# A change to a kernel

A Trainium2 kernel in raw Bass. Each change is traced through the code before it is run; then its result is given, and at the end why.

## The inputs

From the reference program:

~~~python
kernel_name = 'mk_macaron_d1_jaxref_r8_663ae5'
_drawn_inputs = setup_inputs
def setup_inputs(seed: int=0):
    np.random.seed(seed)
    _w = jnp.asarray
    def _L0_attn_setup():
        import jax, jax.numpy as jnp
        import numpy as np
        import math
        DIM_EMB = 128
        DIM_QK = 128
        DIM_V = 128
        NORM_FACT = 1.0 / math.sqrt(DIM_EMB)
        key = jax.random.key(seed)
        k0, k1, k2, k3 = jax.random.split(key, 4)
        x = jax.random.normal(k0, (4, 512, DIM_EMB), dtype=jnp.float32)
        s = 1.0 / math.sqrt(DIM_EMB)
        Wq = jax.random.uniform(k1, (DIM_QK, DIM_EMB), jnp.float32, -s, s)
        Wk = jax.random.uniform(k2, (DIM_QK, DIM_EMB), jnp.float32, -s, s)
        Wv = jax.random.uniform(k3, (DIM_V, DIM_EMB), jnp.float32, -s, s)
        return {'x': x, 'Wq': Wq, 'Wk': Wk, 'Wv': Wv}
    _L0_attn_in = _L0_attn_setup()
    def _L0_ffn_setup():
        import jax, jax.numpy as jnp
        import numpy as np
        TOP_K = 8
        key = jax.random.key(seed)
        ks = jax.random.split(key, 6)
        B, S, D, F, E = (2, 128, 128, 64, 64)
        x = jax.random.normal(ks[0], (B, S, D), dtype=jnp.float32)
        centroids = jax.random.normal(ks[1], (E, D), dtype=jnp.float32) * 0.05
        expert_biases = jnp.zeros((E,), dtype=jnp.float32)
        Ws_up = jax.random.normal(ks[2], (D, F), dtype=jnp.float32) / np.sqrt(D)
        Ws_down = jax.random.normal(ks[3], (F, D), dtype=jnp.float32) / np.sqrt(F)
        W_up = jax.random.normal(ks[4], (E, D, F), dtype=jnp.float32) / np.sqrt(D)
        W_down = jax.random.normal(ks[5], (E, F, D), dtype=jnp.float32) / np.sqrt(F)
        return {'x': x, 'centroids': centroids, 'expert_biases': expert_biases, 'Ws_up': Ws_up, 'Ws_down': Ws_down, 'W_up': W_up, 'W_down': W_down}
    _L0_ffn_in = _L0_ffn_setup()
    _d = {'L0_attn_x': _L0_attn_in['x'], 'L0_attn_Wq': _L0_attn_in['Wq'], 'L0_attn_Wk': _L0_attn_in['Wk'], 'L0_attn_Wv': _L0_attn_in['Wv'], 'L0_ffn_centroids': _L0_ffn_in['centroids'], 'L0_ffn_expert_biases': _L0_ffn_in['expert_biases'], 'L0_ffn_Ws_up': _L0_ffn_in['Ws_up'], 'L0_ffn_Ws_down': _L0_ffn_in['Ws_down'], 'L0_ffn_W_up': _L0_ffn_in['W_up'], 'L0_ffn_W_down': _L0_ffn_in['W_down']}
    _x0 = _d['L0_attn_x']
    _d['L0_attn_x'] = jax.random.normal(jax.random.fold_in(jax.random.key(seed), 1), (1, 2048, 128), dtype=_x0.dtype)
    del _x0
    return _d
def setup_inputs(seed=0):
    import zlib
    import numpy as np
    out = dict(_drawn_inputs(seed))
    spreads = {'L0_ffn_expert_biases': (0.0, 0.1)}
    factors = {}
    for name, (base, spread) in spreads.items():
        noise = np.random.default_rng([zlib.crc32(name.encode()), seed]).standard_normal(out[name].shape)
        drawn = base * np.exp(spread * noise) if base else spread * noise
        out[name] = jnp.asarray(drawn.astype(out[name].dtype))
    for name, factor in factors.items():
        out[name] = (out[name] * factor).astype(out[name].dtype)
    return out
~~~

## The kernel

This version passes the check below. Parts that the changes do not touch are left out, as marked.

~~~python
import itertools
from contextlib import ExitStack
import concourse.bass as bass
from concourse import mybir
F32 = mybir.dt.float32
F32R = mybir.dt.float32r
ALU = mybir.AluOpType
ACT = mybir.ActivationFunctionType
AX = mybir.AxisListType.X
P = 128
CH = 512
TPC = CH // P
EPS = 1e-5
TOP = 8
LAG = 4
NG, NGP = 3, 5
NH = 4
NB = 6
EARLY = 6
STORE = 30
GT = 2
PRE = 6
FIRST = 12
LEADS = (4, 2)
WARM = 5
T_XT, T_AFF = 12, 13
SHARE = (0, 0, 1, 7)
LOWEST = -3.4e38
TINY = 1e-15
def macaron_kernel(nc, x_d, wup_d, wdn_d, wsup_d, wsdn_d, cent_d, bias_d, wq_d, wk_d, wv_d, gates_d, out_d):
    T, D = x_d.shape
    E = cent_d.shape[1]
    F = wsup_d.shape[1]
    assert D == P and 2 * F == P and 2 * E == P and T % CH == 0
    NT = T // P
    NCH = T // CH
    PAIRS = E // 2
    UNITS = PAIRS + 1
    NQ = NT // GT
    GW = GT * P
    KB = T // CH
    NORM = 1.0 / float(D) ** 0.5
    NR = 14
    WP = 8
    PW = E * F // WP
    x_v = x_d.rearrange("(c p t) d -> p c t d", p=P, t=TPC)
    out_v = out_d.rearrange("(c p t) d -> p c t d", p=P, t=TPC)
    with ExitStack() as ctx:
        def sb(name, shape, dt=F32, stack=ctx):
            return stack.enter_context(nc.sbuf_tensor(name, shape, dt))
        def sem(name):
            return ctx.enter_context(nc.semaphore(name))
# ... lines 53 to 70 left out
        SM = E + F + 2 * D
# ... lines 72 to 79 left out
        LOADED = E + F + D
        cwT = sb("cwT", [P, CH], F32R)
        stat = sb("stat", [P, 2, TPC, 6])
        mv = sb("mv", [P, 2, TPC, 2])
        rs = sb("rs", [P, 2, 4, TPC])
        rec = sb("rec", [P, TPC, E])
        sil = sb("sil", [P, TPC, E])
        rest = sb("rest", [P, TPC, E])
        top = sb("top", [P, TPC, TOP])
        wsum = sb("wsum", [P, 2, TPC])
# ... lines 90 to 102 left out
        xnT, xn = [xnT_a, xnT_b], [xn_a, xn_b]
        biased, aff = [biased_a, biased_b], [aff_a, aff_b]
# ... lines 105 to 111 left out
        bank = [ctx.enter_context(nc.psum_tensor(f"bank{i}", [P, CH], F32)) for i in range(4)]
        lrow = ctx.enter_context(nc.psum_tensor("lrow", [P, 4 * CH], F32))
# ... lines 114 to 116 left out
        mp, mq = bank[2], bank[3]
# ... lines 118 to 131 left out
        s_gates, s_gout = sem("gates_copied"), sem("gates_stored")
# ... lines 133 to 137 left out
        s_dve = sem("dve_step")
        p_st, p_rs, p_xn, p_xT, p_hi, p_lo = (sem("p_" + n) for n in ("stats", "rstd", "xn", "xT", "hi", "lo"))
        p_aff, p_affs, p_bias, p_max, p_sil, p_top, p_w, p_inv, p_cw, p_cwT, p_cwr = (
            sem("p_" + n) for n in ("aff", "aff_read", "biased", "max", "sil", "top", "w", "inv", "cw", "cwT", "cwT_read"))
        z_y, z_yT, z_x = (sem("z_" + n) for n in ("y", "yT", "x"))
        e_y, e_yT, e_x, e_st, e_rs, e_xn, e_xT, e_hi, e_lo = (
            sem("e_" + n) for n in ("y", "yT", "x", "stats", "rstd", "xn", "xT", "hi", "lo"))
        e_pr, e_prhi, e_prlo = sem("e_proj"), sem("e_proj_hi"), sem("e_proj_lo")
        e_vhi, e_v = sem("e_value_hi"), sem("e_value_lo")
# ... lines 147 to 151 left out
        def chunk(parts, c):
            return [a[:, c * CH:(c + 1) * CH] for a in parts]
        def proj_bank(c):
            return bank[0][:, :] if c == NCH - 1 else mq[:, :]
        def values(c, h):
            return v[h][:, c * TPC:(c + 1) * TPC, :]
        def early_unit(u, n):
            return n % NCH == 0 and 1 <= u <= EARLY
        def nth_gated(u, n):
            return n * PAIRS + u
        def nth_spread(u, n):
            return n // NCH * EARLY + u - 1
        def landed(u, n):
            slot, last = (nth_gated(u, n) - 1) % NB, nth_gated(u, n) - 1
            return sum(not early_unit(w % PAIRS + 1, w // PAIRS) for w in range(slot, last + 1, NB))
        def slot_of(u, n):
            return (nth_gated(u, n) - 1) % NB
        def on_pool(U):
            n, u = divmod(U, UNITS)
            return u % 3 != 0 and (u < UNITS - 1 or n % NCH < NCH - 1)
        def lows(U, pool):
            return sum(on_pool(w) == pool for w in range(U + 1))
        def wait_low(eng, U):
            pool = on_pool(U)
            eng.wait_ge(s_glop if pool else s_glo, lows(U, pool))
        def flat(t):
            return t[:, :, :].rearrange("p t d -> p (t d)")
        def gated_at(U):
            if on_pool(U):
                return gated[:, (lows(U, True) - 1) % NG, :]
            return hid[U % NH]
        def low_part(eng, U):
            m = P if U % UNITS else F
            eng.wait_ge(s_ghi, U + 1)
            return eng.tensor_tensor(gpart[1][0:m, U % NGP, :], gated_at(U)[0:m, :],
                                     gpart[0][0:m, U % NGP, :].bitcast(F32), ALU.subtract)
        def wait_hid_free(eng, U):
            if on_pool(U):
                eng.wait_ge(s_gated, nth_gated(U % UNITS, U // UNITS))
            else:
                wait_low(eng, U)
        def piece(k, part):
            w = (wup[part], flat(wdn[part]))[k % 2]
            return w[:, (k // 2) * PW:(k // 2 + 1) * PW]
        block = ctx.enter_context(nc.Block())
        @block.sync
        def _(sp):
            def load_x(c):
                sp.dma_start(x[:, c * TPC:(c + 1) * TPC, :], x_v[:, c, :, :]).then_inc(s_x[c], 16)
# ... lines 201 to 204 left out
            def load_piece(k):
                if k >= NR:
                    sp.wait_ge(s_w, k - NR + 1)
                src = (wup_d, wdn_d)[k % 2][:, (k // 2) * PW:(k // 2 + 1) * PW]
                sp.dma_start(raw[:, k % NR, :], src).then_inc(s_raw[k % NR], 16)
# ... lines 210 to 213 left out
            def store_gates(n):
                sp.wait_ge(s_gates, n + 1)
                sp.dma_start(gates_d[n], gates[:, :]).then_inc(s_gout, 16)
            for n in range(2 * NCH):
# ... lines 218 to 240 left out
            sp.dma_start(out_v[:, NCH - 1, 0:GT, :], x[:, NT - TPC:NT - GT, :]).then_inc(s_out, 16)
            sp.wait_ge(s_out, 16 * (NCH + 1))
        @block.gpsimd
        def _(pool):
            steps = [0]
            def link(ins):
                steps[0] += 1
                ins.then_inc(s_pool, 1)
                pool.wait_ge(s_pool, steps[0])
            def rstd(k, n, stats, done):
                pool.wait_ge(stats, n + 1)
                ve, y = (rs[:, k, i, :] for i in range(2))
                link(nc.gpsimd.tensor_scalar(ve, mv[:, k, :, 1], EPS, None, ALU.add))
                nc.gpsimd.tensor_tensor(y, ve, mhalf[:, :], ALU.pow).then_inc(done, 1)
            def piece_lo(k):
                pool.wait_ge(s_whi, k + 1)
                nc.gpsimd.tensor_tensor(piece(k, 1), raw[:, k % NR, :], piece(k, 0).bitcast(F32), ALU.subtract).then_inc(s_w, 1)
            def weights(n):
                pool.wait_ge(p_sil, n + 1)
                pool.wait_ge(p_top, n + 1)
                link(nc.gpsimd.tensor_tensor(rec[:, :, :], rec[:, :, :], sil[:, :, :], ALU.mult))
                nc.gpsimd.tensor_tensor(rec[:, :, :], rec[:, :, :], rest[:, :, :], ALU.mult).then_inc(p_w, 1)
            def normed_weights(n):
                pool.wait_ge(p_inv, n + 1)
                inv = wsum[:, 1, :].unsqueeze(2).to_broadcast([P, TPC, E])
                nc.gpsimd.tensor_tensor(cw2[:, :, 0:E], rec[:, :, :], inv, ALU.mult).then_inc(p_cw, 1)
            def value_parts(c):
                pool.wait_ge(e_xn, TPC * (c + 1))
                nc.gpsimd.tensor_copy(values(c, 0), xn2[:, :, :]).then_inc(e_vhi, 1)
                pool.wait_ge(e_vhi, c + 1)
                nc.gpsimd.tensor_tensor(values(c, 1), xn2[:, :, :], values(c, 0).bitcast(F32), ALU.subtract).then_inc(e_v, 1)
            nc.gpsimd.memset(eps[:, 0:1], EPS).then_inc(s_eps, 1)
            link(nc.gpsimd.memset(ident[:, :], 0.0))
            nc.gpsimd.affine_select(out=ident[:, :], in_=ident[:, :], compare_op=ALU.not_equal, fill=1.0,
                                    base=0, pattern=[[-1, P]], channel_multiplier=1).then_inc(s_id, 1)
            for i, src in enumerate((wq_d, wk_d)):
                nc.gpsimd.dma_start(raw_qk[:, i * D:(i + 1) * D], src).then_inc(s_qk, 16)
            nc.gpsimd.memset(cw2[:, :, E:2 * E], 0.0).then_inc(s_zero, 1)
            link(nc.gpsimd.memset(mhalf[:, :], -0.5))
            for f in range(2):
                for c in range(NCH):
                    n = f * NCH + c
                    if n == NCH:
                        rstd(0, n, p_st, p_rs)
                    if n == 0:
                        for k in range(PRE):
                            piece_lo(k)
                    for u in range(UNITS):
                        if on_pool(n * UNITS + u):
                            low_part(nc.gpsimd, n * UNITS + u).then_inc(s_glop, 1)
                        if n == 0 and u % 2 == 0 and PRE + u // 2 < 2 * WP:
                            piece_lo(PRE + u // 2)
                        if c + 1 < NCH:
                            if u == 3:
                                rstd(0, n + 1, p_st, p_rs)
                            if u == 18:
                                weights(n + 1)
# ... lines 298 to 306 left out
        def _(act):
            def silu_unit(u, n):
                U = n * UNITS + u
                m = P if u else F
                act.wait_ge(s_hid, U + 1)
                dst = hid[U % NH]
                if early_unit(u, n):
                    if nth_gated(u, n) > NB:
                        act.wait_ge(s_gated, nth_gated(u, n) - NB)
                    dst = wide[:, slot_of(u, n), :]
                nc.scalar.activation(dst[0:m, :], hid[U % NH][0:m, :], ACT.Silu).then_inc(s_silu, 1)
            def hi_unit(u, n):
                U = n * UNITS + u
                m = P if u else F
                if u:
                    act.wait_ge(s_gated, nth_gated(u, n))
                else:
                    act.wait_ge(s_silu, U + 1)
                if U >= NGP:
                    act.wait_ge(s_down, U - NGP + 1)
                nc.scalar.copy(gpart[0][0:m, U % NGP, :], gated_at(U)[0:m, :]).then_inc(s_ghi, 1)
            def pro_hi(n):
                act.wait_ge(p_xT, n + 1)
                nc.scalar.copy(xnT[n // NCH][0][:, n % 2, :], mp[:, :]).then_inc(p_hi, 1)
            def pro_sil(n):
                act.wait_ge(p_affs, n)
                nc.scalar.activation(sil[:, :, :], aff[n // NCH][:, :, :], ACT.Silu).then_inc(p_sil, 1)
            def pro_cwT(n):
                act.wait_ge(p_cwT, n + 1)
                if n % NCH == 0:
                    nc.scalar.copy(cwT[:, :], mp[:, :]).then_inc(p_cwr, 1)
                if n:
                    act.wait_ge(s_gout, 16 * n)
                nc.scalar.copy(gates[:, :], mp[0:E, :]).then_inc(s_gates, 1)
            def epi_y(n):
                act.wait_ge(s_down, (n + 1) * UNITS)
                if n:
                    act.wait_ge(e_yT, n)
                nc.scalar.mul(yT[:, :], yacc[n % 2][:, :], 0.5).then_inc(e_y, 1)
            def last_rms():
                nc.scalar.activation(eps[:, 4:5], eps[:, 0:1], ACT.Sqrt)
                act.wait_ge(e_st, NCH)
                nc.scalar.activation(rs[:, 1, 0, :], mv[:, 1, :, 1], ACT.Sqrt, bias=eps[:, 0:1]).then_inc(e_rs, 1)
                nc.scalar.activation(eps[:, 5:6], eps[:, 0:1], ACT.Exp)
            def epi_hi(c):
                act.wait_ge(e_xT, c + 1)
                nc.scalar.copy(chunk(kT, c)[0], mq[:, :]).then_inc(e_hi, 1)
            def epi_proj_hi(c):
                act.wait_ge(e_pr, c + 1)
                nc.scalar.copy(chunk(qT, c)[0], proj_bank(c)).then_inc(e_prhi, 1)
            def turned_hi():
                act.wait_ge(w_T, 1)
                nc.scalar.copy(qT[0][:, 0:2 * D], bank[1][:, 0:2 * D]).then_inc(w_hi, 1)
            def qk_hi():
                act.wait_ge(w_A, 1)
                nc.scalar.copy(wqk[0], bank[1][:, 2 * D:3 * D]).then_inc(w_Ahi, 1)
            def piece_hi(k):
                act.wait_ge(s_raw[k % NR], 16 * (k // NR + 1))
                nc.scalar.copy(piece(k, 0), raw[:, k % NR, :]).then_inc(s_whi, 1)
            def make_sel():
                cols = spread[:, 0:2 * EARLY].bitcast(F32).rearrange("p (i e) -> p i e", e=2)
                nc.scalar.copy(sel[:, :, :, :], cols.unsqueeze(3).to_broadcast([P, EARLY, 2, F])).then_inc(s_sel, 1)
            def first_hi(h):
                act.wait_ge((f_xT, p_xT)[h], 1)
                nc.scalar.copy(xnT[0][0][:, 0, h * GW:(h + 1) * GW], (mp, mq)[h][:, 0:GW]).then_inc((f_hi, p_hi)[h], 1)
            act.dma_start(x[:, 2:TPC, :], x_v[:, 0, GT:TPC, :]).then_inc(s_x0b, 16)
            act.dma_start(rawd[:, :], wsdn_d).then_inc(s_value, 16)
# ... lines 374 to 378 left out
            act.wait_ge(p_st, 1)
            nc.scalar.activation(rs[:, 0, 0, :], mv[:, 0, :, 1], ACT.Sqrt, bias=eps[:, 0:1]).then_inc(p_rs, 1)
            nc.scalar.activation(eps[:, 2:3], eps[:, 0:1], ACT.Sigmoid)
            for f in range(2):
                for c in range(NCH):
                    n = f * NCH + c
                    if c == 0:
                        if f == 0:
# ... lines 387 to 394 left out
                            act.wait_ge(f_bias, 1)
                            nc.scalar.activation(flat(sil), bank[0][:, 0:TPC * E], ACT.Sigmoid).then_inc(p_sil, 1)
                            nc.scalar.activation(eps[:, 3:4], eps[:, 0:1], ACT.Silu)
                            piece_hi(1)
                            silu_unit(0, n)
# ... lines 400 to 407 left out
                    for u in range(UNITS):
# ... lines 409 to 412 left out
                        if c or u > 1 - f:
                            hi_unit(*((u - 1, n) if u else (UNITS - 1, n - 1)))
                        if c + 1 < NCH:
                            if u == 9:
# ... lines 417 to 448 left out
                    def exp_bank(t, j):
                        if j == 0:
                            act.wait_ge(a_mx, t + 1)
                        if t:
                            act.wait_ge(a_t, KB * (t - 1) + j + 1)
                        nc.scalar.activation(prow[:, j * CH:(j + 1) * CH], lrow[:, j * CH:(j + 1) * CH], ACT.Exp,
                                             bias=nmax[:, t % 2:t % 2 + 1], accum_out=psums[:, t, j:j + 1]).then_inc(a_exp, 1)
                    def turn_hi(t, q):
                        act.wait_ge(a_t, 4 * t + q + 1)
                        if t // GT >= 2 and t % GT == 0 and q == 0:
                            act.wait_ge(a_o, t // GT - 1)
                        nc.scalar.copy(pT[0][:, t // GT % 2, 4 * q:4 * q + 4, t % GT * P:(t % GT + 1) * P],
                                       tb[q % 2][:, :].rearrange("p (k n) -> p k n", n=P)).then_inc(a_thi, 1)
                    def o_copy(g):
                        act.wait_ge(a_o, g + 1)
                        if g:
                            act.wait_ge(a_oT, g)
                        nc.scalar.copy(oT[0][:, :], ob[g % 2][:, 0:GW]).then_inc(a_oc, 1)
# ... lines 467 to 489 left out
        def _(dve):
            steps = [0]
            def link(ins):
                steps[0] += 1
                ins.then_inc(s_dve, 1)
                dve.wait_ge(s_dve, steps[0])
            def gate_unit(u, n):
                U = n * UNITS + u
# ... lines 498 to 503 left out
                if early_unit(u, n):
                    dve.wait_ge(s_gate, nth_spread(u, n) + 1)
                    a, b = g, gate[(u + 1) % 2]
                else:
                    dve.wait_ge(s_wide[slot_of(u, n)], 32 * landed(u, n))
                    a, b = hid[U % NH], g
                nc.vector.tensor_tensor(gated_at(U), a, b, ALU.mult).then_inc(s_gated, 1)
            def lo_unit(u, n):
                if not on_pool(n * UNITS + u):
                    low_part(nc.vector, n * UNITS + u).then_inc(s_glo, 1)
            def raw_stats(k, c, tiles):
                for i in tiles:
                    ins = nc.vector.bn_stats(stat[:, k, i, :], x[:, c * TPC + i, :])
                return ins
            def stats(k, c, done, tiles=range(TPC)):
                link(raw_stats(k, c, tiles))
                for i in range(TPC):
                    ins = nc.vector.bn_aggr(mv[:, k, i, :], stat[:, k, i, :])
                ins.then_inc(done, 1)
            def normed(k, n, c, dst, ready, done, tiles=range(TPC)):
                if 0 in tiles:
                    dve.wait_ge(ready, n + 1)
                    ve, y, t, r = (rs[:, k, i, :] for i in range(4))
                    link(nc.vector.tensor_tensor(t, y, ve, ALU.mult))
                    link(nc.vector.scalar_tensor_tensor(out=t, in0=t, scalar=-0.5, in1=y, op0=ALU.mult, op1=ALU.mult))
                    link(nc.vector.scalar_tensor_tensor(out=r, in0=t, scalar=1.5, in1=y, op0=ALU.add, op1=ALU.mult))
                for i in tiles:
                    nc.vector.tensor_scalar(dst[:, i, :], x[:, c * TPC + i, :], mv[:, k, i, 0:1],
                                            rs[:, k, 3, i:i + 1], ALU.subtract, ALU.mult).then_inc(done, 1)
            def last_normed():
                dve.wait_ge(e_rs, NCH)
                link(nc.vector.reciprocal(rs[:, 1, 3, :], rs[:, 1, 0, :]))
                for i in range(TPC):
                    nc.vector.tensor_scalar(xn2[:, i, :], x[:, NT - TPC + i, :], mv[:, 1, i, 0:1],
                                            rs[:, 1, 3, i:i + 1], ALU.subtract, ALU.mult).then_inc(e_xn, 1)
            def pro_lo(n):
                dve.wait_ge(p_hi, n + 1)
                hi, lo = (a[:, n % 2, :] for a in xnT[n // NCH])
                nc.vector.tensor_tensor(lo, mp[:, :], hi.bitcast(F32), ALU.subtract).then_inc(p_lo, 1)
            def bc(ap):
                return ap.unsqueeze(1).to_broadcast([P, TPC, E])
            def pro_aff(n, step):
                f = n // NCH
                ps = mp[:, 0:TPC * E].rearrange("p (t e) -> p t e", e=E)
                if step == 0:
                    dve.wait_ge(p_aff, n + 1)
                    link(nc.vector.tensor_scalar(rec[:, :, :], ps, 0.0, 2 * TINY, ALU.is_ge, ALU.mult))
                    nc.vector.scalar_tensor_tensor(out=aff[f][:, :, :], in0=ps, scalar=TINY, in1=rec[:, :, :],
                                                   op0=ALU.subtract, op1=ALU.add).then_inc(p_affs, 1)
                else:
                    nc.vector.tensor_tensor(biased[f][:, :, :], ps, bc(bias[:, :]), ALU.add).then_inc(p_bias, 1)
            def pro_top(n, step):
                b = biased[n // NCH]
                if step == 0:
                    dve.wait_ge(p_affs, n)
                    nc.vector.reciprocal(rec[:, :, :], aff[n // NCH][:, :, :])
                if step == 1:
                    dve.wait_ge(p_bias, n)
                    for i in range(TPC):
                        ins = nc.vector.max(top[:, i, :], b[:, i, :])
                    ins.then_inc(p_max, 1)
                if step == 2:
                    dve.wait_ge(p_max, n + 1)
                    for i in range(TPC):
                        ins = nc.vector.match_replace(rest[:, i, :], top[:, i, :], b[:, i, :], LOWEST)
                    link(ins)
                    nc.vector.tensor_tensor(rest[:, :, :], rest[:, :, :], b[:, :, :], ALU.not_equal).then_inc(p_top, 1)
            def first_normed():
                dve.wait_ge(p_rs, 1)
                link(nc.vector.reciprocal(rs[:, 0, 3, :], rs[:, 0, 0, :]))
                for i in range(TPC):
                    nc.vector.tensor_scalar(xn[0][:, i, :], x[:, i, :], mv[:, 0, i, 0:1],
                                            rs[:, 0, 3, i:i + 1], ALU.subtract, ALU.mult).then_inc(p_xn, 1)
            def first_lo(h):
                dve.wait_ge((f_hi, p_hi)[h], 1)
                hi, lo = (a[:, 0, h * GW:(h + 1) * GW] for a in xnT[0])
                nc.vector.tensor_tensor(lo, (mp, mq)[h][:, 0:GW], hi.bitcast(F32), ALU.subtract).then_inc((f_lo, p_lo)[h], 1)
            def first_top():
                b = biased[0]
                dve.wait_ge(s_bias, 16)
                dve.wait_ge(p_aff, 1)
                nc.vector.tensor_tensor(b[:, :, :], bank[0][:, 0:TPC * E].rearrange("p (t e) -> p t e", e=E),
                                        bc(bias[:, :]), ALU.add).then_inc(f_bias, 1)
                dve.wait_ge(f_bias, 1)
                for i in range(TPC):
                    ins = nc.vector.max(top[:, i, :], b[:, i, :])
                ins.then_inc(p_max, 1)
                dve.wait_ge(p_max, 1)
                for i in range(TPC):
                    ins = nc.vector.match_replace(rest[:, i, :], top[:, i, :], b[:, i, :], LOWEST)
                ins.then_inc(p_top, 1)
            def first_chosen():
                dve.wait_ge(p_sil, 1)
                dve.wait_ge(p_top, 1)
                nc.vector.scalar_tensor_tensor(out=rec[:, :, :], in0=rest[:, :, :], scalar=LOWEST, in1=sil[:, :, :],
                                               op0=ALU.is_equal, op1=ALU.mult).then_inc(p_w, 1)
            def chosen(n):
                dve.wait_ge(p_sil, n + 1)
                dve.wait_ge(p_top, n + 1)
                link(nc.vector.tensor_tensor(rec[:, :, :], rec[:, :, :], sil[:, :, :], ALU.mult))
                nc.vector.tensor_tensor(rec[:, :, :], rec[:, :, :], rest[:, :, :], ALU.mult).then_inc(p_w, 1)
            def first_weights(n):
                pro_sum(n)
                dve.wait_ge(p_inv, n + 1)
                inv = wsum[:, 1, :].unsqueeze(2).to_broadcast([P, TPC, E])
                few = 2 * EARLY
                nc.vector.tensor_tensor(rest[:, :, 0:few].bitcast(F32R), rec[:, :, 0:few], inv[:, :, 0:few], ALU.mult)
                link(nc.vector.tensor_tensor(cw2[:, :, 0:E], rec[:, :, :], inv, ALU.mult))
                nc.vector.tensor_tensor(cw2[:, :, E:E + few], cw2[:, :, 0:few], rest[:, :, 0:few], ALU.subtract).then_inc(p_cw, 1)
            def pro_sum(n):
                dve.wait_ge(p_w, n + 1)
                link(nc.vector.tensor_reduce(wsum[:, 0, :], rec[:, :, :], AX, ALU.add))
                link(nc.vector.tensor_scalar(wsum[:, 0, :], wsum[:, 0, :], 1e-8, None, ALU.add))
                nc.vector.reciprocal(wsum[:, 1, :], wsum[:, 0, :]).then_inc(p_inv, 1)
            def epi_x(n, c):
                dve.wait_ge(e_yT, n + 1)
                nc.vector.tensor_tensor(x[:, c * TPC:(c + 1) * TPC, :], x[:, c * TPC:(c + 1) * TPC, :],
                                        mq[:, :].rearrange("p (t d) -> p t d", d=D), ALU.add).then_inc(e_x, 1)
            def epi_lo(c):
                dve.wait_ge(e_hi, c + 1)
                hi, lo = chunk(kT, c)
                nc.vector.tensor_tensor(lo, mq[:, :], hi.bitcast(F32), ALU.subtract).then_inc(e_lo, 1)
            def epi_proj_lo(c):
                dve.wait_ge(e_prhi, c + 1)
                hi, lo = chunk(qT, c)
                nc.vector.tensor_tensor(lo, proj_bank(c), hi.bitcast(F32), ALU.subtract).then_inc(e_prlo, 1)
            def turned_lo():
                dve.wait_ge(w_hi, 1)
                nc.vector.tensor_tensor(qT[1][:, 0:2 * D], bank[1][:, 0:2 * D], qT[0][:, 0:2 * D].bitcast(F32), ALU.subtract).then_inc(w_lo, 1)
            def qk_lo():
                dve.wait_ge(w_Ahi, 1)
                nc.vector.tensor_tensor(wqk[1], bank[1][:, 2 * D:3 * D], wqk[0].bitcast(F32), ALU.subtract).then_inc(w_Alo, 1)
            def epi_stats(c):
                dve.wait_ge(e_x, c + 1)
                stats(1, c, e_st)
            def max_bank(t, j):
                dve.wait_ge(a_l, KB * t + j + 1)
                return nc.vector.reduce_max(pmax[:, j:j + 1], lrow[:, j * CH:(j + 1) * CH], AX)
            def row_max(t):
                if t >= 2:
                    dve.wait_ge(a_exp, KB * (t - 1))
                nc.vector.tensor_reduce(nmax[:, t % 2:t % 2 + 1], pmax[:, :], AX, ALU.max, negate=True).then_inc(a_mx, 1)
            dve.wait_ge(s_x[0], 16)
            raw_stats(0, 0, (0, 1))
            dve.wait_ge(s_x0b, 16)
            stats(0, 0, p_st, (2, 3))
            dve.wait_ge(s_id, 1)
            nc.vector.tensor_tensor(spread[:, :], ident[:, 0:E], ident[:, E:2 * E], ALU.add).then_inc(s_spread, 1)
            for f in range(2):
                for c in range(NCH):
                    n = f * NCH + c
                    if c == 0:
                        if f == 0:
                            first_normed()
                            def small_lo(k, parts, whole, lo, hi):
                                dve.wait_ge(s_wh, k + 1)
                                nc.vector.tensor_tensor(parts[1][:, lo:hi], whole[:, lo:hi], parts[0][:, lo:hi].bitcast(F32),
                                                        ALU.subtract).then_inc(s_wl, 1)
                            small_lo(0, small, raws, 0, E + F)
                            first_lo(0)
# ... lines 664 to 671 left out
                    for u in range(UNITS):
                        gate_unit(u, n)
                        if c or u > 1 - f:
                            lo_unit(*((u - 1, n) if u else (UNITS - 1, n - 1)))
                        if c + 1 < NCH:
                            if u == 0:
# ... lines 678 to 682 left out
                            if u == 5:
                                normed(0, n + 1, c + 1, xn[f], p_rs, p_xn, (0, 1))
                            if u == 6:
                                normed(0, n + 1, c + 1, xn[f], p_rs, p_xn, (2, 3))
                            if u == 9:
                                pro_lo(n + 1)
# ... lines 689 to 700 left out
                        if c:
                            if u == 9:
                                epi_x(n - 1, c - 1)
                            if f == 0:
                                if u == 10:
                                    epi_stats(c - 1)
                                if u == 16:
                                    if c > 1:
                                        dve.wait_ge(e_v, c - 1)
                                    normed(1, c - 1, c - 1, xn2, e_rs, e_xn, (0, 1))
                                if u == 17:
                                    normed(1, c - 1, c - 1, xn2, e_rs, e_xn, (2, 3))
                                if u == 21:
                                    epi_lo(c - 1)
# ... lines 715 to 720 left out
                    if c == NCH - 1:
                        lo_unit(UNITS - 1, n)
                        if f == 1:
                            for h in range(2):
                                dve.wait_ge(z_yT, h + 1)
                                half = x[:, NT - TPC + h * GT:NT - TPC + (h + 1) * GT, :]
                                nc.vector.tensor_tensor(half, half, (mq, mp)[h][:, 0:GW].rearrange("p (t d) -> p t d", d=D),
                                                        ALU.add).then_inc(z_x, 1)
                        if f == 0:
                            epi_x(n, c)
# ... lines 731 to 736 left out
                            epi_lo(c)
                            link(max_bank(0, KB - 1))
                            row_max(0)
                if f == 0:
                    def turn_lo(t, q):
                        if t == 0 and q == 0:
                            dve.wait_ge(e_v, NCH)
                        dve.wait_ge(a_thi, 4 * t + q + 1)
                        at = (slice(None), t // GT % 2, slice(4 * q, 4 * q + 4), slice(t % GT * P, (t % GT + 1) * P))
                        nc.vector.tensor_tensor(pT[1][at], tb[q % 2][:, :].rearrange("p (k n) -> p k n", n=P),
                                                pT[0][at].bitcast(F32), ALU.subtract).then_inc(a_tlo, 1)
                    def inverse(g):
                        link(nc.vector.tensor_reduce(pinv[:, g % 2, :, 0], psums[:, GT * g:GT * (g + 1), :], AX, ALU.add))
                        link(nc.vector.reciprocal(pinv[:, g % 2, :, 1], pinv[:, g % 2, :, 0]))
                        link(nc.vector.tensor_scalar(pinv[:, g % 2, :, 0], pinv[:, g % 2, :, 1], NORM, None, ALU.mult))
                    def lo_o(g):
                        dve.wait_ge(a_oc, g + 1)
                        if g:
                            dve.wait_ge(a_oT, g)
                        nc.vector.tensor_tensor(oT[1][:, :], ob[g % 2][:, 0:GW], oT[0][:, :].bitcast(F32), ALU.subtract).then_inc(a_ol, 1)
                    def add_o(g):
                        dve.wait_ge(a_oT, g + 1)
                        inverse(g)
                        for i in range(GT):
                            ins = nc.vector.scalar_tensor_tensor(
                                out=x[:, GT * g + i, :], in0=ob[g % 2][:, GW + i * P:GW + (i + 1) * P],
                                scalar=pinv[:, g % 2, i, 0:1], in1=x[:, GT * g + i, :], op0=ALU.mult, op1=ALU.add)
                        ins.then_inc(a_x, 1)
                    for t in range(NT):
                        if t == T_XT:
                            normed(0, NCH, 0, xn[1], p_rs, p_xn)
                        for j in range(KB):
                            if t and j < KB - 1:
                                turn_lo(t - 1, j)
                                max_bank(t, j)
                                if t == 2 and j == 0:
                                    epi_proj_lo(NCH - 1)
                                if t % GT == 1 and t // GT >= 2 and j == 0:
                                    lo_o(t // GT - 2)
                        if t:
                            link(max_bank(t, KB - 1))
                            row_max(t)
                            turn_lo(t - 1, KB - 1)
                        if t % GT == 1 and t // GT >= 2:
                            add_o(t // GT - 2)
                        if t == T_XT - 2:
                            stats(0, 0, p_st)
                        if t == T_XT:
                            pro_lo(NCH)
# ... lines 786 to 802 left out
        def _(pe):
            def product(out, a, b):
                nc.tensor.matmul(out, a[0], b[1], start=True, stop=False)
                nc.tensor.matmul(out, a[1], b[0], start=False, stop=False)
                return nc.tensor.matmul(out, a[0], b[0], start=False, stop=True)
            def up(u, n):
                U = n * UNITS + u
                if n == 0 and u and (u - 1) % (PAIRS // WP) == 0:
                    pe.wait_ge(s_w, 2 * ((u - 1) // (PAIRS // WP)) + 1)
                if U >= NH:
                    wait_hid_free(pe, U - NH)
                w = [a[:, (u - 1) * P:u * P] for a in wup] if u else wsup
                product(hid[U % NH][0:P if u else F, :], w, [a[:, n % 2, :] for a in xnT[n // NCH]]).then_inc(s_hid, 1)
            def spread_gate(u, n):
                if early_unit(u, n):
                    if u > 2:
                        pe.wait_ge(s_gated, nth_gated(u - 2, n))
                    if u == 1:
                        pe.wait_ge(s_sel, n // NCH + 1)
                        if n:
                            pe.wait_ge(a_tlo, 4 * NT)
                    if u == 2 and n:
                        pe.wait_ge(a_x, NQ)
                    one = sel[:, u - 1, :, :].rearrange("p e f -> p (e f)")
                    nc.tensor.matmul(gate[(u + 1) % 2], one, cwT[:, :], start=True, stop=True).then_inc(s_gate, 1)
            def down(u, n):
                U = n * UNITS + u
                m = P if u else F
                if n == 0 and u and (u - 1) % (PAIRS // WP) == 0:
                    pe.wait_ge(s_w, 2 * ((u - 1) // (PAIRS // WP)) + 2)
# ... lines 833 to 838 left out
                wait_low(pe, U)
                w = [a[:, u - 1, :] for a in wdn] if u else [a[:, :] for a in wsdn]
                g = [a[0:m, U % NGP, :] for a in gpart]
                y = yacc[n % 2][:, :]
                nc.tensor.matmul(y, w[0], g[1], start=(u == 0), stop=False)
                nc.tensor.matmul(y, w[1], g[0], start=False, stop=False)
                nc.tensor.matmul(y, w[0], g[0], start=False, stop=(u == UNITS - 1)).then_inc(s_down, 1)
            def turn(src, ps, done):
                for i in range(TPC):
                    ins = nc.tensor.transpose(ps[:, i * P:(i + 1) * P], src[:, i * P:(i + 1) * P], ident[:, :])
                ins.then_inc(done, 1)
            def turn_tiles(src, ps, ready, n, done):
                for i in range(TPC):
                    pe.wait_ge(ready, TPC * n + i + 1)
                    ins = nc.tensor.transpose(ps[:, i * P:(i + 1) * P], src[:, i, :], ident[:, :])
                ins.then_inc(done, 1)
            def pro_xT(n):
                if n:
                    pe.wait_ge(s_gates, n)
                turn_tiles(xn[n // NCH], mp, p_xn, n, p_xT)
            def pro_aff(n):
                pe.wait_ge(p_lo, n + 1)
                for i in range(TPC):
                    ins = product(mp[:, i * E:(i + 1) * E], [a[:, n % 2, i * P:(i + 1) * P] for a in xnT[n // NCH]], cen)
                ins.then_inc(p_aff, 1)
            def pro_cw(n):
                pe.wait_ge(p_cw, n + 1)
                if n % NCH == 0:
                    turn(flat(cw2), mp, p_cwT)
                else:
                    for i in range(TPC):
                        ins = nc.tensor.transpose(mp[0:E, i * P:(i + 1) * P], cw2[:, i, 0:E], ident[:, :])
                    ins.then_inc(p_cwT, 1)
            def epi_yT(n):
                pe.wait_ge(e_y, n + 1)
                if 0 < n < NCH:
                    pe.wait_ge(e_prlo, n)
                elif n == 0:
                    pe.wait_ge(s_gated, EARLY)
                else:
                    pe.wait_ge(e_x, n)
                turn(yT, mq, e_yT)
            def epi_xT(c):
                turn_tiles(xn2, mq, e_xn, c, e_xT)
            def epi_proj(c):
                pe.wait_ge(e_lo, c + 1)
                product(proj_bank(c), wqk, chunk(kT, c)).then_inc(e_pr, 1)
            def turn_weights():
                pe.wait_ge(s_qk, 16 * 2)
                pe.wait_ge(s_gated, EARLY)
                for i in range(2):
                    ins = nc.tensor.transpose(bank[1][:, i * D:(i + 1) * D], raw_qk[:, i * D:(i + 1) * D], ident[:, :])
                ins.then_inc(w_T, 1)
            def qk_weights():
                pe.wait_ge(w_lo, 1)
                product(bank[1][:, 2 * D:3 * D], wqT, wkT).then_inc(w_A, 1)
            def keep_warm(times):
                for _ in range(times):
                    nc.tensor.matmul(bank[0][:, 0:GW], ident[:, :], ident[:, :].unsqueeze(1).to_broadcast([P, GW // P, P]),
                                     start=True, stop=True)
            def logits(t, j):
                if t:
                    pe.wait_ge(a_exp, KB * (t - 1) + j + 1)
                product(lrow[:, j * CH:(j + 1) * CH], [a[:, t * P:(t + 1) * P] for a in qT],
                        [a[:, j * CH:(j + 1) * CH] for a in kT]).then_inc(a_l, 1)
            def first_xT():
                for i in range(TPC):
                    h, at = i // GT, i % GT * P
                    pe.wait_ge(p_xn, i + 1)
                    ins = nc.tensor.transpose((mp, mq)[h][:, at:at + P], xn[0][:, i, :], ident[:, :])
                    if i % GT == GT - 1:
                        ins.then_inc((f_xT, p_xT)[h], 1)
            def first_aff():
                pe.wait_ge(s_wl, 1)
                for i in range(TPC):
                    pe.wait_ge((f_lo, p_lo)[i // GT], 1)
                    ins = product(bank[0][:, i * E:(i + 1) * E], [a[:, 0, i * P:(i + 1) * P] for a in xnT[0]], cen)
                ins.then_inc(p_aff, 1)
            def stay_awake(times):
                for _ in range(times):
                    nc.tensor.matmul(bank[1][:, 0:GW], ident[:, :], ident[:, :].unsqueeze(1).to_broadcast([P, GW // P, P]),
                                     start=True, stop=True)
            pe.wait_ge(s_id, 1)
            stay_awake(WARM)
            for f in range(2):
                for c in range(NCH):
# ... lines 925 to 969 left out
                    if c == NCH - 1:
# ... lines 971 to 976 left out
                        if f == 1:
                            pe.wait_ge(e_x, 2 * NCH - 1)
                            for h in range(2):
                                pe.wait_ge(z_y, h + 1)
                                for i in range(GT):
                                    at = (h * GT + i) * P
                                    ins = nc.tensor.transpose((mq, mp)[h][:, i * P:(i + 1) * P], yT[:, at:at + P], ident[:, :])
                                ins.then_inc(z_yT, 1)
                        if f == 0:
# ... lines 986 to 994 left out
                if f == 0:
                    def turn_p(t, q):
                        pe.wait_ge(a_exp, KB * t + q + 1)
                        if 4 * t + q >= 2:
                            pe.wait_ge(a_tlo, 4 * t + q - 1)
                        if q == 0 and t == T_XT:
                            pe.wait_ge(p_lo, NCH + 1)
                        if q == 0 and t == T_AFF:
                            pe.wait_ge(p_bias, NCH)
                        turn(prow[:, q * CH:(q + 1) * CH], tb[q % 2], a_t)
                    def weigh(g, ks):
# ... lines 1006 to 1020 left out
                    def turn_o(g):
                        pe.wait_ge(a_ol, g + 1)
                        for i in range(GT):
                            ins = product(ob[g % 2][:, GW + i * D:GW + (i + 1) * D],
                                          [a[:, i * P:(i + 1) * P] for a in oT], wv)
                        ins.then_inc(a_oT, 1)
# ... lines 1027 to 1058 left out
def kernel(L0_attn_x, L0_attn_Wq, L0_attn_Wk, L0_attn_Wv, L0_ffn_centroids, L0_ffn_expert_biases,
# ... lines 1060 to 1081 left out
    args = [nc.dram_tensor("in_" + n, a.shape, mybir.dt.from_np(a.dtype), kind="ExternalInput").ap() for n, a in arrays.items()]
    gates = nc.dram_tensor("gates_dram", (2 * (b * s // CH), e, CH), F32, kind="Internal").ap()
    out = nc.dram_tensor("out_dram", (b * s, d), F32, kind="ExternalOutput").ap()
# ... lines 1085 to 1088 left out
~~~

## The check

Each version is built for the chip and then run in the instruction-level simulator with its race detector on. The run must end, and the outputs must be finite and agree with the reference within bounds. A version can fail by a data race, a semaphore race, a deadlock, NaN or inf, wrong values, a read of memory that it has not written, or a refusal by the build. The simulator fills memory that was never written with NaN and refuses most reads of bytes that still belong to an earlier tile.

## Change 1, to the kernel above

~~~diff
--- before.py
+++ after.py
@@ -256,10 +256,8 @@
                 pool.wait_ge(s_whi, k + 1)
                 nc.gpsimd.tensor_tensor(piece(k, 1), raw[:, k % NR, :], piece(k, 0).bitcast(F32), ALU.subtract).then_inc(s_w, 1)
             def weights(n):
-                pool.wait_ge(p_sil, n + 1)
                 pool.wait_ge(p_top, n + 1)
-                link(nc.gpsimd.tensor_tensor(rec[:, :, :], rec[:, :, :], sil[:, :, :], ALU.mult))
-                nc.gpsimd.tensor_tensor(rec[:, :, :], rec[:, :, :], rest[:, :, :], ALU.mult).then_inc(p_w, 1)
+                nc.gpsimd.tensor_tensor(rec[:, :, :], rec[:, :, :], sil[:, :, :], ALU.mult).then_inc(p_w, 1)
             def normed_weights(n):
                 pool.wait_ge(p_inv, n + 1)
                 inv = wsum[:, 1, :].unsqueeze(2).to_broadcast([P, TPC, E])
@@ -329,8 +327,12 @@
                 act.wait_ge(p_xT, n + 1)
                 nc.scalar.copy(xnT[n // NCH][0][:, n % 2, :], mp[:, :]).then_inc(p_hi, 1)
             def pro_sil(n):
-                act.wait_ge(p_affs, n)
-                nc.scalar.activation(sil[:, :, :], aff[n // NCH][:, :, :], ACT.Silu).then_inc(p_sil, 1)
+                if n == NCH:
+                    act.wait_ge(p_affs, n)
+                else:
+                    act.wait_ge(p_bias, n)
+                dst = flat(sil) if n == NCH else mp[:, 0:TPC * E]
+                nc.scalar.activation(dst, flat(aff[n // NCH]), ACT.Silu).then_inc(p_sil, 1)
             def pro_cwT(n):
                 act.wait_ge(p_cwT, n + 1)
                 if n % NCH == 0:
@@ -520,16 +522,28 @@
                 for i in range(TPC):
                     ins = nc.vector.bn_aggr(mv[:, k, i, :], stat[:, k, i, :])
                 ins.then_inc(done, 1)
-            def normed(k, n, c, dst, ready, done, tiles=range(TPC)):
+            def newton(k, ve, t, r):
+                y = rs[:, k, 1, :]
+                link(nc.vector.tensor_tensor(t, y, ve, ALU.mult))
+                link(nc.vector.scalar_tensor_tensor(out=t, in0=t, scalar=-0.5, in1=y, op0=ALU.mult, op1=ALU.mult))
+                link(nc.vector.scalar_tensor_tensor(out=r, in0=t, scalar=1.5, in1=y, op0=ALU.add, op1=ALU.mult))
+            def normed(k, n, c, dst, ready, done, tiles):
+                ve, t, r = (mp[:, TPC * E + (3 * k + i) * TPC:TPC * E + (3 * k + i + 1) * TPC] for i in range(3))
                 if 0 in tiles:
                     dve.wait_ge(ready, n + 1)
-                    ve, y, t, r = (rs[:, k, i, :] for i in range(4))
-                    link(nc.vector.tensor_tensor(t, y, ve, ALU.mult))
-                    link(nc.vector.scalar_tensor_tensor(out=t, in0=t, scalar=-0.5, in1=y, op0=ALU.mult, op1=ALU.mult))
-                    link(nc.vector.scalar_tensor_tensor(out=r, in0=t, scalar=1.5, in1=y, op0=ALU.add, op1=ALU.mult))
+                    dve.wait_ge(s_gates, n if k == 0 else n + 2)
+                    link(nc.vector.tensor_scalar(ve, mv[:, k, :, 1], EPS, None, ALU.add))
+                    newton(k, ve, t, r)
                 for i in tiles:
-                    nc.vector.tensor_scalar(dst[:, i, :], x[:, c * TPC + i, :], mv[:, k, i, 0:1],
-                                            rs[:, k, 3, i:i + 1], ALU.subtract, ALU.mult).then_inc(done, 1)
+                    nc.vector.scalar_tensor_tensor(out=dst[:, i, :], in0=x[:, c * TPC + i, :], scalar=mv[:, k, i, 0:1],
+                                                   in1=r[:, i:i + 1].to_broadcast([P, D]), op0=ALU.subtract,
+                                                   op1=ALU.mult).then_inc(done, 1)
+            def attention_normed():
+                dve.wait_ge(p_rs, NCH + 1)
+                newton(0, *(rs[:, 0, i, :] for i in (0, 2, 3)))
+                for i in range(TPC):
+                    nc.vector.tensor_scalar(xn[1][:, i, :], x[:, i, :], mv[:, 0, i, 0:1],
+                                            rs[:, 0, 3, i:i + 1], ALU.subtract, ALU.mult).then_inc(p_xn, 1)
             def last_normed():
                 dve.wait_ge(e_rs, NCH)
                 link(nc.vector.reciprocal(rs[:, 1, 3, :], rs[:, 1, 0, :]))
@@ -567,7 +581,13 @@
                     for i in range(TPC):
                         ins = nc.vector.match_replace(rest[:, i, :], top[:, i, :], b[:, i, :], LOWEST)
                     link(ins)
-                    nc.vector.tensor_tensor(rest[:, :, :], rest[:, :, :], b[:, :, :], ALU.not_equal).then_inc(p_top, 1)
+                    if n == NCH:
+                        out = other = rec[:, :, :]
+                    else:
+                        dve.wait_ge(p_sil, n + 1)
+                        out, other = sil[:, :, :], mp[:, 0:TPC * E].rearrange("p (t e) -> p t e", e=E)
+                    nc.vector.scalar_tensor_tensor(out=out, in0=rest[:, :, :], scalar=LOWEST, in1=other,
+                                                   op0=ALU.is_equal, op1=ALU.mult).then_inc(p_top, 1)
             def first_normed():
                 dve.wait_ge(p_rs, 1)
                 link(nc.vector.reciprocal(rs[:, 0, 3, :], rs[:, 0, 0, :]))
@@ -600,8 +620,7 @@
             def chosen(n):
                 dve.wait_ge(p_sil, n + 1)
                 dve.wait_ge(p_top, n + 1)
-                link(nc.vector.tensor_tensor(rec[:, :, :], rec[:, :, :], sil[:, :, :], ALU.mult))
-                nc.vector.tensor_tensor(rec[:, :, :], rec[:, :, :], rest[:, :, :], ALU.mult).then_inc(p_w, 1)
+                nc.vector.tensor_tensor(rec[:, :, :], rec[:, :, :], sil[:, :, :], ALU.mult).then_inc(p_w, 1)
             def first_weights(n):
                 pro_sum(n)
                 dve.wait_ge(p_inv, n + 1)
@@ -612,8 +631,9 @@
                 nc.vector.tensor_tensor(cw2[:, :, E:E + few], cw2[:, :, 0:few], rest[:, :, 0:few], ALU.subtract).then_inc(p_cw, 1)
             def pro_sum(n):
                 dve.wait_ge(p_w, n + 1)
-                link(nc.vector.tensor_reduce(wsum[:, 0, :], rec[:, :, :], AX, ALU.add))
-                link(nc.vector.tensor_scalar(wsum[:, 0, :], wsum[:, 0, :], 1e-8, None, ALU.add))
+                total = (mp if n else bank[0])[:, TPC * E:TPC * E + TPC] if n != NCH else wsum[:, 0, :]
+                link(nc.vector.tensor_reduce(total, rec[:, :, :], AX, ALU.add))
+                link(nc.vector.tensor_scalar(wsum[:, 0, :], total, 1e-8, None, ALU.add))
                 nc.vector.reciprocal(wsum[:, 1, :], wsum[:, 0, :]).then_inc(p_inv, 1)
             def epi_x(n, c):
                 dve.wait_ge(e_yT, n + 1)
@@ -764,7 +784,7 @@
                         ins.then_inc(a_x, 1)
                     for t in range(NT):
                         if t == T_XT:
-                            normed(0, NCH, 0, xn[1], p_rs, p_xn)
+                            attention_normed()
                         for j in range(KB):
                             if t and j < KB - 1:
                                 turn_lo(t - 1, j)
~~~

### Trace

1. The hunks, in the diff's order.
- `weights`: drops the `p_sil` wait and the multiply by `rest`. It now does `rec *= sil` and increments `p_w`.
- `pro_sil`: for n other than NCH=4 it waits `p_bias` and writes `mp[:, 0:256]`. For n=4 it keeps `p_affs` and writes `sil`.
- `normed`: scratch `ve, t, r` moves from `rs` to `mp` columns 256..267 (k=0) and 268..279 (k=1), with waits on `s_gates`. The reciprocal root goes in as a broadcast `in1`.
- `newton` and `attention_normed` are new.
- `pro_top` step 2: the mask becomes `is_equal LOWEST` times `mp` (into `sil`), or times `rec` in place at n=4.
- `chosen`: one multiply.
- `pro_sum`: the sum goes to `bank[0][:, 256:260]` (n=0), `mp[:, 256:260]`, or `wsum` (n=4).
- Attention loop: calls `attention_normed()`.

2. Arithmetic. The old form was rec = (1/aff) * silu(aff) * (rest != b). `match_replace` puts `LOWEST` exactly at the eight chosen places, so `rest == LOWEST` is the same mask. For n=1, `sil` = mask * silu and then `rec *= sil`. For n=4, rec = mask/aff, and `chosen` multiplies by `sil` from ACT. n=0 keeps `first_chosen`. The values agree.

3. Does `p_bias >= n` cover `aff` and the reads of `mp`? `first_top` increments `f_bias`, so `p_bias` is 1 after chunk 1. Step 1 has no `p_aff` wait of its own and relies on step 0, which waits `p_aff` and writes `aff`. VectorE is strict FIFO and `p_bias` fires on completion of the later instruction. When ACT overwrites `mp[:, 0:256]`, the reads of `ps` are over. That wait is stricter than `p_affs`.

4. The value written to PSUM. ACT writes fp32 into `mp[:, 0:256]`, 1 KiB, inside one bank. `dve.wait_ge(p_sil, n + 1)` precedes the read; `p_sil` is 1 from n=0 and 2 from n=1. PE next writes `mp` in `pro_cw(n)` after `p_cw >= n+1`, which follows `p_inv`, `p_w` and `p_top`. This closes.

5. Reuse of `sil`. For n=2 VectorE overwrites `sil` after Pool's read in `weights(1)`; `pro_sum(1)` on VectorE waited `p_w >= 2` before. At n=4 ACT writes `sil` after `p_affs >= 4`, raised by VectorE after `pro_sum(3)`. At n=5 the previous reader is `chosen(4)` on VectorE itself, behind `p_w`. `rec` in `weights` comes from step 0, earlier on VectorE than `p_top`. The removed `p_sil` wait is inherited through `p_top`. `aff` is rewritten only after VectorE has seen `p_sil`.

6. Can the new `p_sil` wait deadlock? ACT's `pro_sil(n)` needs `p_bias`, issued before step 2. ACT also needs `hi_unit(u - 1, n)`, hence `s_gated` of that unit. If step 2 sits at unit k, ACT must reach `pro_sil` by unit k+1. The unit numbers are in omitted lines. The printed Pool call `weights(n + 1)` at u=18 only shows that both are expected before then. No cycle is visible.

7. Operand rules. `newton` reads `y` from SBUF and `ve` or `t` from PSUM, one PSUM tensor each. The final `scalar_tensor_tensor` has `x` in SBUF, `mv` as a [P,1] scalar and `r` in PSUM. `pro_top` has `rest` in SBUF and `mp` in PSUM. The PSUM page allows VectorE one PSUM tensor input, and all writes here are fp32. Nothing illegal; Pool touches no PSUM.

8. `normed` k=0, during chunk 0: `normed(0, 1, ...)` at u=5 waits `s_gates >= 1`, raised by `pro_cwT(0)` after its last read of `mp`. During chunk 2, n=3 waits 3, chunk 2's own copy. At f=1, n=7 waits 7. The scratch therefore never meets the old gates. Each step of `newton` is linked, so `r` is complete before the tiles read it.

9. Can PE overwrite `r` while tiles still read it? `r` for k=0 is columns 264..267. `turn_tiles` writes tile 2's transpose into columns 256..383 after `p_xn >= 4n+3`, the increment of tile 2. Tile 3 still reads `r[:, 3:4]`, column 267. The `p_xn` wait alone does not order that pair. Tile 0's transpose into columns 0..127 of the same bank could also meet the reads for tile 1.

10. Other ordering for step 9. Tiles 2 and 3 are issued at VectorE's u=6; `lo_unit(6)` and `gate_unit(7)` come after them. `on_pool` is false for u=6, so a PE wait for unit 6's low part goes through `s_glo` and covers tile 3. `up(10)` has it, since NH=4 gives `wait_hid_free` of unit 6, and `down(6)` has it through `wait_low`. If `pro_xT(n + 1)` is issued behind either, both the overwrite and the bank meeting are ordered. ACT's slot at u=9, left out, and VectorE's `pro_lo` at u=9 place it near there. The calling lines of PE are left out, so the step stays open: ordered behind `up(10)`, unordered if nothing beyond unit 5 was waited for.

11. `normed` k=1, at u=16 and 17 of chunk c: n=c-1, so the wait is `s_gates >= c+1`, chunk c's own copy. Columns 268..279 are outside `mp[:, 0:256]`. PE's next full write of `mp` is `pro_cw(c + 1)` behind `p_inv`, or the next transposes, later in VectorE's queue provided `pro_sum` comes after u=17. A meeting in the bank with ACT's `pro_sil` is excluded if step 2, with its `p_sil` wait, precedes u=16; that placement is left out.

12. `pro_sum`. For n=1 the total sits in `mp[:, 256:260]`, written and read between `p_w` and `p_inv`; PE's `pro_cw` waits behind that. For n=0 it sits in `bank[0][:, 256:260]`, beyond the 256 affinity columns. `keep_warm` writes columns 0..255 of that bank, and `down` may start there if `yacc[0]` is bank 0; the calls that place both are left out. At n=4 `wsum` is used.

13. `attention_normed` waits `p_rs >= 5` as before, uses `rs` rows 0, 1, 2 and 3, and gives four increments of `p_xn`. Pool's `rstd` still writes row 0. No counts change.

14. Weighing. The arithmetic, counts, operand rules and the reuse of `sil` and `rec` close. The riskiest access is tile 3's read of column 267 against tile 2's transpose, closed by the wait for unit 6's low part if PE transposes behind `up(10)` or `down(6)`. If that fails, it is a data race in PSUM; the bank 0 scratch at n=0 is the second candidate for the same class. The forecast leans narrowly towards passing, with a race as the alternative.

Verdict before the run: it passes the check (chance of passing: 57 in 100).

### Result

The version failed with a data race.

~~~text
PsumBankConflict: PSUM bank conflict (core 0): PE WRITE(bank2) and the earlier DVE READ(bank2) both use PSUM bank 2, partitions 0-31, and nothing orders them: the earlier instruction is DVE instruction #59 and engine PE is only synchronized with DVE instructions through #55.
Prior Instruction I-3200 : DVE TensorScalarPtr out=[dt.float32@xn_a_set+384:[[512, 128], [1, 128]]] in=[dt.float32@x_set+896:[[2048, 128], [1, 128]], dt.float32@mv_set+6:[[16, 128], [1, 1]], dt.float32@bank2_set+267:[[512, 128], [0, 128]]] op0=AluOpType.subtract reverse0=False op1=AluOpType.mult reverse1=False apply_transpose=False is_tensor_scalar_addr=False is_scalar_tensor_tensor=True is_tensor_tensor_scan=False negate_second_output=False  update:S[p_xn]++1
Current Instruction I-5278 :  PE Matmult wait:S[p_xn]>=5 out=[dt.float32@bank2_set:[[512, 128], [1, 128]]] in=[dt.float32@ident_set:[[128, 128], [1, 128]], dt.float32@xn_a_set:[[512, 128], [1, 128]]] start_tensor_calc=True stop_tensor_calc=True is_transpose=True tile_size=(128, 128) tile_position=(0, 0) 
~~~

## Trying a fix

Step 9 found it. The earlier DVE read at `bank2_set+267` is tile 3's `r[:, 3:4]`; PE's write is tile 0's transpose for n=1, behind `p_xn>=5` only. DVE synchronised only through #55, not #59, shows that step 10's unit 6 ordering was absent.

~~~diff
--- before.py
+++ after.py
@@ -876,4 +876,5 @@
                 if n:
                     pe.wait_ge(s_gates, n)
+                pe.wait_ge(p_xn, TPC * (n + 1))
                 turn_tiles(xn[n // NCH], mp, p_xn, n, p_xT)
             def pro_aff(n):
~~~

`p_xn >= 4(n + 1)` is reached only after all four tiles have read `r`, so no transpose into `mp` meets them. `turn_tiles` already ends on this count, with no PE signal between its tiles, so no new deadlock arises. `epi_xT` writes `mq`, away from `r`. The remaining risk is a conflict that this one hid: ACT's write of `mp` near the k=1 scratch, placed by lines left out. Passing looks more likely than not. Chance of passing: 72 in 100.

The patched version passed the check.

The run confirms that the wait closes the conflict in the simulator and that nothing hidden behind it tripped a check; the patched version was not run on a chip. It is a cure. "Step 9 found it" says too much: step 9 set tile 3's read against tile 2's transpose, and the reported write is tile 0's. What it gives up is the overlap of the first transposes with the later tiles. At n=4 the wait is more than needed, as `attention_normed` keeps its root in `rs`. Keeping `r` in SBUF would be another place to mend.

## Why change 1 failed

The deciding rule comes from the Trainium skill's PSUM page: two engines must be ordered on a PSUM bank and quadrant, even when they touch different columns. Before the change the scale operand lay in `rs`, in SBUF, so no tile read the bank and one `p_xn` increment per tile was enough.

A chip is exposed too: the page records a TensorE write against a VectorE read as `PSUM_COLLISION` with wrong data. Whether these instructions overlap in time there was not run.

The trace in hindsight. Step 9 found the danger to tile 3's read but paired it with tile 2's transpose, and made tile 0's meeting in the bank an aside, limited to "the reads for tile 1"; tiles 1 to 3 all read `mp`. Step 10 is right that a wait in `up(10)` or `down(6)` would cover tile 3, and it left the step open. What fails is its inference from the u=9 slots, so far as it takes `pro_xT` to be behind one of them: the report shows tile 0's transpose issued ahead of both waits, though it does not show the unit at which `pro_xT` is called. Step 14 then leaned on "if PE transposes behind" them, and named tile 2's transpose as the riskiest write where tile 0's already meets the reads. No printed line placed the transposes there. The new bank reads had no wait made for them on PE, so the open step should have carried the forecast to a race.

Step 12's second candidate, the `bank[0]` total at n=0, is unchanged in the patched version, so it tripped nothing in the simulator; the calls that place its guards are in lines left out. The arithmetic, the `s_gates` counts and the operand checks hold on recount.

To carry over. When a per-tile operand moves from SBUF into a PSUM bank that TensorE refills tile by tile, check that the first refill is ordered after the last tile's read, by bank and quadrant and not by column. An ordering that rests on where a call sits closes a step only when the line that places the call has been read.
